# The schedule that places the next head pair's projection tasks in the attention stage's windows

A Trainium2 kernel in raw Bass, reviewed for correctness before it was run.

## The reference

~~~python
import numpy as np
import jax
import jax.numpy as jnp
def _softmax(x, axis=-1):
    return jax.nn.softmax(x, axis=axis)
def _gelu(x):
    return jax.nn.gelu(x, approximate=True)
def _silu(x):
    return jax.nn.silu(x)
def _sigmoid(x):
    return jax.nn.sigmoid(x)
def _layernorm(x, axis=-1, eps=1e-05):
    m = jnp.mean(x, axis=axis, keepdims=True)
    v = jnp.var(x, axis=axis, keepdims=True)
    return (x - m) / jnp.sqrt(v + eps)
def _scatter_add(tgt, idx, src, axis=0):
    return tgt.at[idx].add(src)
def _segment_sum(src, seg, n):
    return jax.ops.segment_sum(src, seg, n)
kernel_name = 'mk_xattn_ffn_d2_seqx_r8_b82d88'
def setup_inputs(seed: int=0):
    np.random.seed(seed)
    _w = jnp.asarray
    def _rec_inputs():
        import jax
        import jax.numpy as jnp
        _rk = jax.random.key(seed)
        x = 0.002226 + 0.9996 * jax.random.normal(jax.random.fold_in(_rk, 1), (1, 1024, 128), jnp.float32)
        _lenS = 1024 - jax.random.randint(jax.random.fold_in(_rk, 7), (1,), 0, max(1, 1024 // 4) + 1, jnp.int32)
        _lenS2 = 6404 - jax.random.randint(jax.random.fold_in(_rk, 8), (1,), 0, max(1, 6404 // 4) + 1, jnp.int32)
        _ctx_1024P = jax.random.normal(jax.random.fold_in(_rk, 11), (1, 16, 128), jnp.float32)
        _ctx_1024c = jax.random.dirichlet(jax.random.fold_in(_rk, 511), 0.3 * jnp.ones((16,), jnp.float32), (1, 6404))
        _ctx_1024t = jnp.einsum('bsk,bkd->bsd', _ctx_1024c, _ctx_1024P)
        _ctx_1024t = _ctx_1024t * jax.lax.rsqrt(jnp.mean(jnp.square(_ctx_1024t)) + 1e-12) * 0.953939
        ctx_1024 = -0.000125008 + 0.999885 * (_ctx_1024t + 0.3 * jax.random.normal(jax.random.fold_in(_rk, 611), (1, 6404, 128), jnp.float32))
        return (x, ctx_1024)
    x, ctx_1024 = _rec_inputs()
    def _L0_xattn_setup():
        import jax, jax.numpy as jnp
        import numpy as np
        EPS = 1e-05
        def layer_norm(x, g, b):
            mu = jnp.mean(x, axis=-1, keepdims=True)
            var = jnp.var(x, axis=-1, keepdims=True)
            return (x - mu) * jax.lax.rsqrt(var + EPS) * g + b
        key = jax.random.key(seed)
        ks = jax.random.split(key, 8)
        dim, heads, dim_head = (128, 16, 64)
        inner = heads * dim_head
        b, n, m = (8, 512, 64)
        s = dim ** (-0.5)
        return {'x': jax.random.normal(ks[0], (b, n, dim), jnp.float32), 'latents': jax.random.normal(ks[1], (b, m, dim), jnp.float32), 'ln_m_g': jnp.ones((dim,), jnp.float32), 'ln_m_b': jnp.zeros((dim,), jnp.float32), 'ln_l_g': jnp.ones((dim,), jnp.float32), 'ln_l_b': jnp.zeros((dim,), jnp.float32), 'Wq': jax.random.normal(ks[2], (dim, inner), jnp.float32) * s, 'Wkv': jax.random.normal(ks[3], (dim, 2 * inner), jnp.float32) * s, 'Wout': jax.random.normal(ks[4], (inner, dim), jnp.float32) * s}
    _L0_xattn_all = _L0_xattn_setup()
    _L0_xattn_in = {k: v for k, v in _L0_xattn_all.items() if k in ('ln_m_g', 'ln_m_b', 'ln_l_g', 'ln_l_b', 'Wq', 'Wkv', 'Wout')}
    del _L0_xattn_all
    def _L0_ffn_setup():
        import jax, jax.numpy as jnp
        import numpy as np
        DM = 128
        NEXPERTS = 32
        EXPERTSETS = 4
        EXPERTSIZE = 32
        BATCH, SEQ = (4, 256)
        key = jax.random.key(seed)
        k0, k1, k2, k3 = jax.random.split(key, 4)
        scale = 0.02
        x = jax.random.normal(k0, (BATCH, SEQ, DM), jnp.float32)
        controller = jax.random.normal(k1, (DM, NEXPERTS, EXPERTSETS), jnp.float32) * scale
        f1 = jax.random.normal(k2, (DM, NEXPERTS, EXPERTSETS, EXPERTSIZE), jnp.float32) * scale
        bias = jnp.zeros((NEXPERTS, EXPERTSETS, EXPERTSIZE), jnp.float32)
        f2 = jax.random.normal(k3, (NEXPERTS, EXPERTSETS, EXPERTSIZE, DM), jnp.float32) * scale
        return {'x': x, 'controller': controller, 'f1': f1, 'bias': bias, 'f2': f2}
    _L0_ffn_all = _L0_ffn_setup()
    _L0_ffn_in = {k: v for k, v in _L0_ffn_all.items() if k in ('controller', 'f1', 'bias', 'f2')}
    del _L0_ffn_all
    def _L1_xattn_setup():
        import jax, jax.numpy as jnp
        import numpy as np
        B, C_LEN, Q_LEN, D = (8, 256, 64, 128)
        key = jax.random.key(seed)
        ks = jax.random.split(key, 10)
        scale = 1.0 / np.sqrt(D)
        return {'c': jax.random.normal(ks[0], (B, C_LEN, D), dtype=jnp.float32), 'q': jax.random.normal(ks[1], (B, Q_LEN, D), dtype=jnp.float32), 'w_cq': jax.random.normal(ks[2], (D,), dtype=jnp.float32) * scale, 'b_cq': jax.random.normal(ks[3], (), dtype=jnp.float32) * scale, 'w_c': jax.random.normal(ks[4], (D,), dtype=jnp.float32) * scale, 'b_c': jax.random.normal(ks[5], (), dtype=jnp.float32) * scale, 'w_q': jax.random.normal(ks[6], (D,), dtype=jnp.float32) * scale, 'b_q': jax.random.normal(ks[7], (), dtype=jnp.float32) * scale, 'W_l': jax.random.normal(ks[8], (D, 4 * D), dtype=jnp.float32) * (1.0 / np.sqrt(4 * D)), 'b_l': jax.random.normal(ks[9], (D,), dtype=jnp.float32) * (1.0 / np.sqrt(4 * D))}
    _L1_xattn_all = _L1_xattn_setup()
    _L1_xattn_in = {k: v for k, v in _L1_xattn_all.items() if k in ('w_cq', 'b_cq', 'w_c', 'b_c', 'w_q', 'b_q', 'W_l', 'b_l')}
    del _L1_xattn_all
    def _L1_ffn_setup():
        import jax, jax.numpy as jnp
        import numpy as np
        DM, NEXPERTS, SETS, ESIZE = (128, 32, 4, 32)
        B, S = (2, 1024)
        key = jax.random.key(seed)
        ks = jax.random.split(key, 7)
        sc = 0.02
        return {'x': jax.random.normal(ks[0], (B, S, DM), jnp.float32), 'Wc': jax.random.normal(ks[1], (DM, NEXPERTS, SETS), jnp.float32) * sc, 'bc': jax.random.normal(ks[2], (NEXPERTS, SETS), jnp.float32) * sc, 'W1': jax.random.normal(ks[3], (NEXPERTS, SETS, DM, ESIZE), jnp.float32) * sc, 'b1': jax.random.normal(ks[4], (NEXPERTS, SETS, ESIZE), jnp.float32) * sc, 'W2': jax.random.normal(ks[5], (NEXPERTS, SETS, DM, ESIZE), jnp.float32) * sc, 'b2': jax.random.normal(ks[6], (NEXPERTS, SETS, DM), jnp.float32) * sc}
    _L1_ffn_all = _L1_ffn_setup()
    _L1_ffn_in = {k: v for k, v in _L1_ffn_all.items() if k in ('Wc', 'bc', 'W1', 'b1', 'W2', 'b2')}
    del _L1_ffn_all
    return {'x': x, 'ctx_1024': ctx_1024, 'L0_xattn_ln_m_g': _L0_xattn_in['ln_m_g'], 'L0_xattn_ln_m_b': _L0_xattn_in['ln_m_b'], 'L0_xattn_ln_l_g': _L0_xattn_in['ln_l_g'], 'L0_xattn_ln_l_b': _L0_xattn_in['ln_l_b'], 'L0_xattn_Wq': _L0_xattn_in['Wq'], 'L0_xattn_Wkv': _L0_xattn_in['Wkv'], 'L0_xattn_Wout': _L0_xattn_in['Wout'], 'L0_ffn_controller': _L0_ffn_in['controller'], 'L0_ffn_f1': _L0_ffn_in['f1'], 'L0_ffn_bias': _L0_ffn_in['bias'], 'L0_ffn_f2': _L0_ffn_in['f2'], 'L1_xattn_w_cq': _L1_xattn_in['w_cq'], 'L1_xattn_b_cq': _L1_xattn_in['b_cq'], 'L1_xattn_w_c': _L1_xattn_in['w_c'], 'L1_xattn_b_c': _L1_xattn_in['b_c'], 'L1_xattn_w_q': _L1_xattn_in['w_q'], 'L1_xattn_b_q': _L1_xattn_in['b_q'], 'L1_xattn_W_l': _L1_xattn_in['W_l'], 'L1_xattn_b_l': _L1_xattn_in['b_l'], 'L1_ffn_Wc': _L1_ffn_in['Wc'], 'L1_ffn_bc': _L1_ffn_in['bc'], 'L1_ffn_W1': _L1_ffn_in['W1'], 'L1_ffn_b1': _L1_ffn_in['b1'], 'L1_ffn_W2': _L1_ffn_in['W2'], 'L1_ffn_b2': _L1_ffn_in['b2']}
def reference(x, ctx_1024, L0_xattn_ln_m_g, L0_xattn_ln_m_b, L0_xattn_ln_l_g, L0_xattn_ln_l_b, L0_xattn_Wq, L0_xattn_Wkv, L0_xattn_Wout, L0_ffn_controller, L0_ffn_f1, L0_ffn_bias, L0_ffn_f2, L1_xattn_w_cq, L1_xattn_b_cq, L1_xattn_w_c, L1_xattn_b_c, L1_xattn_w_q, L1_xattn_b_q, L1_xattn_W_l, L1_xattn_b_l, L1_ffn_Wc, L1_ffn_bc, L1_ffn_W1, L1_ffn_b1, L1_ffn_W2, L1_ffn_b2):
    import jax
    import jax.numpy as jnp
    def _L0_xattn_ref(x, latents, ln_m_g, ln_m_b, ln_l_g, ln_l_b, Wq, Wkv, Wout):
        import jax, jax.numpy as jnp
        import numpy as np
        EPS = 1e-05
        def layer_norm(x, g, b):
            mu = jnp.mean(x, axis=-1, keepdims=True)
            var = jnp.var(x, axis=-1, keepdims=True)
            return (x - mu) * jax.lax.rsqrt(var + EPS) * g + b
        heads, dim_head = (16, 64)
        scale = dim_head ** (-0.5)
        x = layer_norm(x, ln_m_g, ln_m_b)
        lat = layer_norm(latents, ln_l_g, ln_l_b)
        b, m, _ = lat.shape
        q = lat @ Wq
        kv_input = jnp.concatenate([x, lat], axis=1)
        kv = kv_input @ Wkv
        k, v = jnp.split(kv, 2, axis=-1)
        def split_heads(t):
            return t.reshape(t.shape[0], t.shape[1], heads, dim_head).transpose(0, 2, 1, 3)
        q, k, v = (split_heads(q), split_heads(k), split_heads(v))
        dots = jnp.einsum('bhid,bhjd->bhij', q, k) * scale
        attn = jax.nn.softmax(dots, axis=-1)
        out = jnp.einsum('bhij,bhjd->bhid', attn, v)
        out = out.transpose(0, 2, 1, 3).reshape(b, m, heads * dim_head)
        return out @ Wout
    def _L0_ffn_ref(x, controller, f1, bias, f2):
        import jax, jax.numpy as jnp
        import numpy as np
        DM = 128
        NEXPERTS = 32
        EXPERTSETS = 4
        EXPERTSIZE = 32
        BATCH, SEQ = (4, 256)
        B, L, d = x.shape
        t = controller.shape[1]
        g = L // t
        grouped = x.reshape(B, g, t, d)
        logits = jnp.einsum('bgtd,des->bgtes', grouped, controller)
        tie = jnp.linspace(0.0, 1e-06, t, dtype=logits.dtype).reshape(t, 1, 1)
        logits = logits + tie
        perm = (logits == jnp.max(logits, axis=-3, keepdims=True)).astype(x.dtype)
        perm = jax.lax.stop_gradient(perm)
        dispatched = jnp.einsum('bgtd,bgtes->bgesd', grouped, perm)
        inner = jax.nn.relu(jnp.einsum('bgesd,desf->bgesf', dispatched, f1) + bias)
        intermediate = jnp.einsum('bgesf,esfd->bgesd', inner, f2)
        out = jnp.einsum('bgesd,bgtes->bgtd', intermediate, perm)
        return out.reshape(B, L, d)
    def _L1_xattn_ref(c, q, w_cq, b_cq, w_c, b_c, w_q, b_q, W_l, b_l):
        import jax, jax.numpy as jnp
        import numpy as np
        B, C_LEN, Q_LEN, D = (8, 256, 64, 128)
        cq = jnp.einsum('bcd,bqd,d->bcq', c, q, w_cq) + b_cq
        s = (c @ w_c + b_c)[:, :, None] + (q @ w_q + b_q)[:, None, :] + cq
        a = jax.nn.softmax(s, axis=2)
        c2q_att = jnp.einsum('bcq,bqd->bcd', a, q)
        b_att = jax.nn.softmax(jnp.max(s, axis=2), axis=1)
        q2c_att = jnp.einsum('bc,bcd->bd', b_att, c)[:, None, :]
        x = jnp.concatenate([c, c2q_att, c * c2q_att, c * q2c_att], axis=-1)
        z = x @ W_l.T + b_l
        return z
    def _L1_ffn_ref(x, Wc, bc, W1, b1, W2, b2):
        import jax, jax.numpy as jnp
        import numpy as np
        DM, NEXPERTS, SETS, ESIZE = (128, 32, 4, 32)
        B, S = (2, 1024)
        b, s, d = x.shape
        g = Wc.shape[1]
        grouped = x.reshape(b, s // g, g, d)
        logits = jnp.einsum('bntd,des->bntes', grouped, Wc) + bc
        tie = jnp.linspace(0.0, 1e-06, g, dtype=x.dtype).reshape(-1, 1, 1)
        logits = logits + tie
        perm = (logits == jnp.max(logits, axis=-3, keepdims=True)).astype(x.dtype)
        permuted = jnp.einsum('bntd,bntes->bnesd', grouped, perm)
        inner = jax.nn.relu(jnp.einsum('bnesd,esdf->bnesf', permuted, W1) + b1)
        result_permuted = jnp.einsum('bnesf,esdf->bnesd', inner, W2) + b2
        result = jnp.einsum('bnesd,bntes->bntd', result_permuted, perm)
        return result.reshape(b, s, d)
    x = x + _L0_xattn_ref(ctx_1024, _layernorm(x, axis=-1), L0_xattn_ln_m_g, L0_xattn_ln_m_b, L0_xattn_ln_l_g, L0_xattn_ln_l_b, L0_xattn_Wq, L0_xattn_Wkv, L0_xattn_Wout)
    x = x + _L0_ffn_ref(_layernorm(x, axis=-1), L0_ffn_controller, L0_ffn_f1, L0_ffn_bias, L0_ffn_f2)
    x = x + _L1_xattn_ref(_layernorm(x, axis=-1), ctx_1024, L1_xattn_w_cq, L1_xattn_b_cq, L1_xattn_w_c, L1_xattn_b_c, L1_xattn_w_q, L1_xattn_b_q, L1_xattn_W_l, L1_xattn_b_l)
    x = x + _L1_ffn_ref(_layernorm(x, axis=-1), L1_ffn_Wc, L1_ffn_bc, L1_ffn_W1, L1_ffn_b1, L1_ffn_W2, L1_ffn_b2)
    return x
_drawn_inputs = setup_inputs
def setup_inputs(seed=0):
    import zlib
    import numpy as np
    out = dict(_drawn_inputs(seed))
    spreads = {'L0_xattn_ln_m_g': (1.0, 0.2),
     'L0_xattn_ln_m_b': (0.0, 0.1),
     'L0_xattn_ln_l_g': (1.0, 0.2),
     'L0_xattn_ln_l_b': (0.0, 0.1),
     'L0_ffn_bias': (0.0, 0.8)}
    factors = {'L0_ffn_f1': 3.155,
     'L1_xattn_w_c': 4.903,
     'L1_ffn_W1': 3.681,
     'L1_ffn_b1': 8.0,
     'L1_ffn_W2': 3.024,
     'L1_ffn_b2': 2.793}
    for name, (base, spread) in spreads.items():
        noise = np.random.default_rng([zlib.crc32(name.encode()), seed]).standard_normal(out[name].shape)
        drawn = base * np.exp(spread * noise) if base else spread * noise
        out[name] = jnp.asarray(drawn.astype(out[name].dtype))
    for name, factor in factors.items():
        out[name] = (out[name] * factor).astype(out[name].dtype)
    return out
~~~

## The kernel before

This version deadlocked:

~~~text
DeadlockException: Deadlock detected!
simulate(): machine quiescent with 7 timeline(s) still parked — deadlock:
  core 0 I-1894: parked on SemWait { wait: SyncWait { sync_type: semaphore, id: 131, ant_name: Some("att_exp_done"), wait_mode: sem_ge_imm, wait_value: Some(244), wait_reg: None }, receive_overhead_ns: 8 }
  core 0 I-42128: parked on SemWait { wait: SyncWait { sync_type: semaphore, id: 130, ant_name: Some("att_scored"), wait_mode: sem_ge_imm, wait_value: Some(242), wait_reg: None }, receive_overhead_ns: 8 }
  core 0 I-42130: parked on DeviceAcquire { device: Engine { engine: Activation, component: WAIT_STAGE }, role: OTHER, parts: DeviceParts { mask: 65535, mode: 0 } }
  core 0 I-48229: parked on SemWait { wait: SyncWait { sync_type: semaphore, id: 126, ant_name: Some("att_y_copied"), wait_mode: sem_ge_imm, wait_value: Some(65), wait_reg: None }, receive_overhead_ns: 7 }
  core 0 I-48230: parked on DeviceAcquire { device: Engine { engine: DVE, component: WAIT_STAGE }, role: OTHER, parts: DeviceParts { mask: 65535, mode: 0 } }
  core 0 I-785: parked on SemWait { wait: SyncWait { sync_type: semaphore, id: 148, ant_name: Some("att_v_out0"), wait_mode: sem_ge_imm, wait_value: Some(192), wait_reg: None }, receive_overhead_ns: 0 }
  core 0 I-9500: parked on SemWait { wait: SyncWait { sync_type: semaphore, id: 164, ant_name: Some("att_v_in0"), wait_mode: sem_ge_imm, wait_value: Some(32), wait_reg: None }, receive_overhead_ns: 12 }
  Core 0: SP waits for an instruction of its own.
[cut]
~~~

Parts that the change does not touch are left out, as marked.

~~~python
import struct
from contextlib import ExitStack
import concourse.bass as bass
from concourse import mybir
F32 = mybir.dt.float32
F16 = mybir.dt.float16
BF16 = mybir.dt.bfloat16
ALU = mybir.AluOpType
ACT = mybir.ActivationFunctionType
AX = mybir.AxisListType
P = 128
TOKENS, CONTEXT, D = 1024, 6404, 128
TOKEN_TILES = TOKENS // P
CTX_TILES = CONTEXT // P
CTX_ROWS = CTX_TILES * P
TAIL = CONTEXT - CTX_ROWS
EPS = 1e-5
HEADS, DH = 16, 64
INNER = HEADS * DH
KEYS = CONTEXT + TOKENS
FULL_TILES = CTX_TILES + TOKEN_TILES
KEY_TILES = FULL_TILES + 1
LATENT_COL = CTX_TILES * P
BANK = 512
K_CHUNKS = -(-KEYS // BANK)
VCOLS = 2 * DH + 1
HALF = TOKENS // 2
PAIRS = FULL_TILES // 2
UNITS = 2 * (PAIRS + 1)
SCALE = DH ** -0.5
LIFT = 6.931471805599453 / SCALE
EXPERTS, SETS, ESIZE = 32, 4, 32
ES = EXPERTS * SETS
GROUP = EXPERTS
GROUPS = TOKENS // GROUP
TIE_STEP = 1e-6 / (GROUP - 1)
# ... lines 37 to 45 left out
class Scope(ExitStack):
# ... lines 47 to 50 left out
    def sb(self, name, shape, dtype=F32):
        return self.enter_context(self.nc.sbuf_tensor(f"{self.name}_{name}", shape, dtype))
    def ps(self, name, shape, dtype=F32):
        return self.enter_context(self.nc.psum_tensor(f"{self.name}_{name}", shape, dtype))
    def sem(self, name):
        sem = self.nc.alloc_semaphore(name=f"{self.name}_{name}")
# ... lines 57 to 101 left out
def stage_prepare(nc, pers, A):
    sc = Scope(nc, "prep", pers.whole)
    with sc:
# ... lines 105 to 110 left out
        NF = 4
        full = sc.sb("full", [P, NF, BANK])
        T = [pers.banks[:, n, :] for n in range(NF)]
        nx = NormState(sc, "nx", TOKEN_TILES)
        nl = NormState(sc, "nl", TOKEN_TILES)
        nk = NormState(sc, "nk", CTX_TILES + 1)
        x_in, w_in, g_in, tail_in = (sc.sem(n) for n in ("x_in", "w_in", "g_in", "tail_in"))
        CL = 5
        PER = CTX_TILES // CL
        ctx_in = [sc.sem(f"ctx_in{n}") for n in range(CL)]
        zeroed, ident_ready = sc.sem("zeroed"), sc.sem("ident_ready")
        vec, tile_ready, transposed = sc.sem("vec"), sc.sem("tile_ready"), sc.sem("transposed")
        full_ready, high_ready, low_ready = sc.sem("full_ready"), sc.sem("high_ready"), sc.sem("low_ready")
        w_high = sc.sem("w_high")
        w_done = sc.sem("w_done")
        X, kvh, kvl, ident = pers.X, pers.kvh, pers.kvl, pers.ident
        def tiles_of(c):
            return [t for t in range(4 * c, min(4 * c + 4, KEY_TILES))]
        def width(c):
            return min(BANK, KEYS - c * BANK)
        block = sc.enter_context(nc.Block())
        @block.sync
        def _(sp):
            sp.dma_start(X[:, :, :], A["x"][0].rearrange("(t p) d -> p t d", p=P)).then_inc(x_in, 16)
            body = A["ctx"][0, 0:CTX_ROWS, :].rearrange("(p t) d -> p t d", p=P)
            for n in range(CL):
                sp.dma_start(ctx[:, n * PER:(n + 1) * PER, :], body[:, n * PER:(n + 1) * PER, :])\
                  .then_inc(ctx_in[n], 16)
            sp.dma_start(tail[:, :], A["ctx"][0, CTX_ROWS:CONTEXT, :]).then_inc(tail_in, 16)
        @block.scalar
        def _(act):
            for n, v in enumerate((A["ln_m_g"], A["ln_m_b"], A["ln_l_g"], A["ln_l_b"])):
                act.dma_start(gains[:, n:n + 1], column(v)).then_inc(g_in, 16)
            act.dma_start(wkv[:, :], A["wkv"]).then_inc(w_in, 16)
            act.dma_start(wq[:, :], A["wq"]).then_inc(w_in, 16)
            norm_sqrt(act, nx, 0, TOKEN_TILES, 1)
            norm_sqrt(act, nl, 0, TOKEN_TILES, 1)
            for n in range(CL):
                norm_sqrt(act, nk, n * PER, (n + 1) * PER, n + 1)
                if n == CL // 2:
                    act.wait_ge(w_in, 32)
                    act.activation(pers.wk_h[:, :], wkv[:, 0:INNER], ACT.Copy).then_inc(w_high, 1)
                    act.activation(pers.wq_h[:, :], wq[:, :], ACT.Copy).then_inc(w_high, 1)
                    act.activation(pers.wv_h[:, :], wkv[:, INNER:2 * INNER], ACT.Copy).then_inc(w_high, 1)
            norm_sqrt(act, nk, CTX_TILES, CTX_TILES + 1, CL + 1, TAIL)
            act.wait_ge(g_in, 64)
            for c in range(K_CHUNKS):
                act.wait_ge(transposed, c + 1)
                if c >= NF:
                    act.wait_ge(low_ready, c - NF + 1)
                w = width(c)
                parts = []
                for t in tiles_of(c):
                    n = TAIL if t == FULL_TILES else P
                    kind = 2 if CTX_TILES <= t < FULL_TILES else 0
                    o = (t % 4) * P
                    if parts and parts[-1][2] == kind:
                        parts[-1][1] = o + n
                    else:
                        parts.append([o, o + n, kind])
                for o0, o1, kind in parts:
                    g, b = gains[:, kind:kind + 1], gains[:, kind + 1:kind + 2]
                    last = act.activation(full[:, c % NF, o0:o1], T[c % NF][:, o0:o1], ACT.Identity, bias=b, scale=g)
                    if o1 == w:
                        last.then_inc(full_ready, 1)
                    last = act.activation(kvh[:, c * BANK + o0:c * BANK + o1], T[c % NF][:, o0:o1], ACT.Identity,
                                          bias=b, scale=g)
                    if o1 == w:
                        last.then_inc(high_ready, 1)
        @block.gpsimd
        def _(pool):
            pool.memset(ident[:, :], 0.0).then_inc(zeroed, 1)
            pool.wait_ge(zeroed, 1)
            pool.affine_select(out=ident[:, :], in_=ident[:, :], compare_op=ALU.not_equal, fill=1.0, base=0,
                               pattern=[[-1, P]], channel_multiplier=1).then_inc(ident_ready, 1)
            pool.wait_ge(w_high, 3)
            pool.tensor_tensor(pers.wk_l[:, :], wkv[:, 0:INNER], pers.wk_h[:, :], op=ALU.subtract).then_inc(w_done, 1)
            pool.tensor_tensor(pers.wq_l[:, :], wq[:, :], pers.wq_h[:, :], op=ALU.subtract).then_inc(w_done, 1)
            pool.tensor_tensor(pers.wv_l[:, :], wkv[:, INNER:2 * INNER], pers.wv_h[:, :], op=ALU.subtract)\
                .then_inc(w_done, 1)
        @block.vector
        def _(dve):
            steps = Steps(dve, vec)
            dve.wait_ge(x_in, 16)
            for t in range(TOKEN_TILES):
                last = dve.bn_stats(nx.stats[:, t, :], X[:, t, :])
            steps.link(last)
            norm_moments(dve, steps, nx, 0, TOKEN_TILES)
            norm_rstd(dve, steps, nx, 0, TOKEN_TILES, 1)
            for t in range(TOKEN_TILES):
                last = normalize(dve, lat[:, t, :], X[:, t, :], nx, t)
            steps.link(last)
            for t in range(TOKEN_TILES):
                last = dve.bn_stats(nl.stats[:, t, :], lat[:, t, :])
            steps.link(last)
            norm_moments(dve, steps, nl, 0, TOKEN_TILES)
            norm_rstd(dve, steps, nl, 0, TOKEN_TILES, 1)
            for n in range(CL):
                dve.wait_ge(ctx_in[n], 16)
                for t in range(n * PER, (n + 1) * PER):
                    last = dve.bn_stats(nk.stats[:, t, :], ctx[:, t, :])
                steps.link(last)
                norm_moments(dve, steps, nk, n * PER, (n + 1) * PER)
            dve.wait_ge(tail_in, 16)
            steps.link(dve.bn_stats(nk.stats[0:TAIL, CTX_TILES, :], tail[:, :]))
            norm_moments(dve, steps, nk, CTX_TILES, CTX_TILES + 1, TAIL)
            norm_rstd(dve, steps, nk, 0, CTX_TILES, CL)
            norm_rstd(dve, steps, nk, CTX_TILES, CTX_TILES + 1, CL + 1, TAIL)
            def low_parts(c):
                dve.wait_ge(full_ready, c + 1)
                dve.wait_ge(high_ready, c + 1)
                k = slice(c * BANK, c * BANK + width(c))
                dve.tensor_tensor(kvl[:, k], full[:, c % NF, 0:width(c)], kvh[:, k], op=ALU.subtract)\
                   .then_inc(low_ready, 1)
            for c in range(K_CHUNKS):
                for t in tiles_of(c):
                    if t < CTX_TILES:
                        i = normalize(dve, ctx[:, t, :], ctx[:, t, :], nk, t)
                    elif t < FULL_TILES:
                        i = normalize(dve, lat[:, t - CTX_TILES, :], lat[:, t - CTX_TILES, :], nl, t - CTX_TILES)
                    else:
                        i = normalize(dve, tail[:, :], tail[:, :], nk, CTX_TILES, TAIL)
                    i.then_inc(tile_ready, 1)
                if c >= 2:
                    low_parts(c - 2)
            low_parts(K_CHUNKS - 2)
            low_parts(K_CHUNKS - 1)
        @block.tensor
        def _(pe):
            pe.wait_ge(ident_ready, 1)
            for c in range(K_CHUNKS):
                if c >= NF:
                    pe.wait_ge(high_ready, c - NF + 1)
                for t in tiles_of(c):
                    pe.wait_ge(tile_ready, t + 1)
                    n = TAIL if t == FULL_TILES else P
                    src = ctx[:, t, :] if t < CTX_TILES else lat[:, t - CTX_TILES, :] if t < FULL_TILES else tail[:, :]
                    last = pe.transpose(T[c % NF][:, (t % 4) * P:(t % 4) * P + n], src, ident[0:n, 0:n])
                last.then_inc(transposed, 1)
def stage_attention(nc, pers, A):
    sc = Scope(nc, "att", pers.whole)
    with sc:
        kc = sc.sb("kc", [P, 2, KEY_TILES * P], F16)
        kd = sc.sb("kd", [P, 2, KEY_TILES * P], F16)
        v = sc.sb("v", [P, 2, KEY_TILES, VCOLS], F16)
        qc = sc.sb("qc", [P, 2, TOKENS], F16)
        qd = sc.sb("qd", [P, 2, TOKENS], F16)
        NP, NL = 3, 3
        prob = [sc.sb(f"prob{n}", [P, 2 * BANK]) for n in range(NP)]
        prob_low = [sc.sb(f"prob_low{n}", [P, 2 * BANK], F16) for n in range(NL)]
        NR = 2
        stage_h = [sc.sb(f"stage_h{n}", [P, BANK], F16) for n in range(NR)]
        stage_l = [sc.sb(f"stage_l{n}", [P, BANK], F16) for n in range(NR)]
        stage_v = [sc.sb(f"stage_v{n}", [P, 2, 4, VCOLS], F16) for n in range(NR)]
        part = sc.sb("part", [P, TOKEN_TILES, K_CHUNKS])
        top = sc.sb("top", [P, TOKEN_TILES], F16)
        ident_h = sc.sb("ident_h", [P, P], F16)
        rden = sc.sb("rden", [P, 4])
        zeros = sc.sb("zeros", [P, 4 * (DH + 1)], F16)
        warm = sc.sb("warm", [1, 1])
        spare = sc.sb("spare", [P, 10])
        k_high = nc.dram_tensor("k_high", (INNER, KEYS), F16, kind="Internal").ap()
        k_low = nc.dram_tensor("k_low", (INNER, KEYS), F16, kind="Internal").ap()
        q_high = nc.dram_tensor("q_high", (INNER, TOKENS), F16, kind="Internal").ap()
        q_low = nc.dram_tensor("q_low", (INNER, TOKENS), F16, kind="Internal").ap()
        v_all = nc.dram_tensor("v_all", (HEADS * P, KEY_TILES * VCOLS), F16, kind="Internal").ap()
        S = [pers.banks[:, n, :] for n in range(3)]
        X = [pers.banks[:, 3 + n, :] for n in range(4)]
        Y = X[0]
        O = pers.banks[:, 7, 0:4 * (DH + 1)]
        names = ("y_ready y_copied y_split constants filled scored exp_done low_split high_done low_done "
                 "max_scored max_taken top_ready top_spread top_placed inverted normalized tail_ready v_ready kd_ready ident_ready").split()
        s = {n: sc.sem(n) for n in names}
        (y_ready, y_copied, y_split, constants, filled, scored, exp_done, low_split, high_done, low_done,
         max_scored, max_taken, top_ready, top_spread, top_placed, inverted, normalized, tail_ready,
         v_ready, kd_ready, ident_ready) = (s[n] for n in names)
        kq_out = [sc.sem(f"kq_out{n}") for n in range(NR)]
        v_out = [sc.sem(f"v_out{n}") for n in range(NR)]
        NF = 8
        first_out = [sc.sem(f"first_out{n}") for n in range(NF)]
        first_copied, first_high = sc.sem("first_copied"), sc.sem("first_high")
        k_in, q_in, v_in = ([sc.sem(f"{n}_in{e}") for e in range(2)] for n in "kqv")
        kvh, kvl, ident, att = pers.kvh, pers.kvl, pers.ident, pers.att
        FIRST_BANKS = [S[0], S[1], S[2], X[1]]
        FIRST_FULL = [att[:, n, 0:BANK] for n in range(NF)]
        parts = part[:, :, :].rearrange("p j c -> p (j c)")
        FIRST_LOW = [att[:, n, BANK:BANK + BANK // 2].bitcast(F16) for n in range(NF)]
        EXP0, HIGH0, LOW0, SPLIT0, NORM0, OUT0 = 2, 3, 3, 3, 1, 32
        MEAN_PAIR = struct.unpack('f', struct.pack('2e', 1.0 / DH, 1.0 / DH))[0]
        SIDE = PAIRS + 1
        LAST = UNITS - 1
        SLOTS = TOKEN_TILES * K_CHUNKS
        PERIODS, OFFSET = UNITS // 2, 12
        HALF_TILES, HEAD_TILES = 2 * PAIRS + 1, 2 * (2 * PAIRS + 1)
        WINDOW = SLOTS // PERIODS
        Q_TASKS, KQ_TASKS = 2, 2 + K_CHUNKS
        V_TASKS = -(-KEY_TILES // 4)
        TASKS = KQ_TASKS + V_TASKS
        BACK_AT, FRONT_AT = 13, 27
        KQ_AT = sorted([*range(0, PERIODS, 2), 9, 19])
        V_AT = [w for w in range(22) if w % 3 != 2 and w != BACK_AT]
        EARLY = WINDOW * (PERIODS - OFFSET)
        FIRST_ORDER = [(j, c) for c in range(K_CHUNKS) for j in range(4)]
        FIRST_ORDER += [(4, c) for c in range(EARLY - len(FIRST_ORDER))]
        def dyn(i, size=1):
            return slice(i, i + size)
        def kwidth(c):
            return min(BANK, KEYS - c * BANK)
        def task_at(e, w):
            if e:
                return KQ_TASKS + V_AT.index(w) if w in V_AT else None
            return KQ_AT.index(w) if w in KQ_AT else None
        def twidth(n):
            return BANK if n < Q_TASKS else kwidth(n - Q_TASKS)
        def vtiles(n):
            g = n - KQ_TASKS
            return list(range(4 * g, min(4 * g + 4, KEY_TILES)))
        def full_tiles(n):
            return sum(t < FULL_TILES for t in vtiles(n))
        def window_at(b, e, w):
            k = (w - OFFSET) % PERIODS
            return (b, e, k) if w < OFFSET else (b + 1, 1 - e, k)
        def place(b, g, i=0):
            return b * HEAD_TILES + g // SIDE * HALF_TILES + 2 * (g % SIDE) + i
        def tiles(g):
            p = g % SIDE
            return list(enumerate((2 * p, 2 * p + 1) if p < PAIRS else (FULL_TILES,)))
        def unit_of(n):
            b, x = divmod(n, HEAD_TILES)
            h, y = divmod(x, HALF_TILES)
            return b, h * SIDE + y // 2, y % 2
        def first_place(n):
            if n < Q_TASKS:
                return qc[:, 0, n * BANK:(n + 1) * BANK]
            return kc[:, 0, (n - Q_TASKS) * BANK:(n - Q_TASKS) * BANK + twidth(n)]
        block = sc.enter_context(nc.Block())
        @block.sync
        def _(sp):
            def rows(b):
                return slice(b * DH, (b + 1) * DH)
            def write_kq(i, n, high, low, high_out, low_out):
                sp.wait_ge(y_split, i * TASKS + n + 1)
                r, w = slice(i * P, (i + 1) * P), twidth(n)
                if n < Q_TASKS:
                    oh, ol = (d[r, n * BANK:n * BANK + w] for d in (q_high, q_low))
                else:
                    c = (n - Q_TASKS) * BANK
                    oh, ol = (d[r, c:c + w] for d in (k_high, k_low))
                sp.dma_start(oh, high[:, 0:w]).then_inc(high_out, 16)
                sp.dma_start(ol, low[:, 0:w]).then_inc(low_out, 16)
            def write_v(i, n):
                sp.wait_ge(y_split, i * TASKS + n + 1)
                r, tt = (n - KQ_TASKS) % NR, vtiles(n)
                w = full_tiles(n)
                c = slice(tt[0] * VCOLS, (tt[0] + w) * VCOLS)
                o = v_all[2 * i * P:(2 * i + 2) * P, c].rearrange("(a p) c -> p a c", p=P)
                sp.dma_start(o, stage_v[r][:, :, 0:w, :].rearrange("p a t c -> p a (t c)")).then_inc(v_out[r], 16)
                if w < len(tt):
                    c = slice(FULL_TILES * VCOLS, KEY_TILES * VCOLS)
                    for a in range(2):
                        o = v_all[(2 * i + a) * P:(2 * i + a) * P + TAIL, c]
                        sp.dma_start(o, stage_v[r][0:TAIL, a, w, :]).then_inc(v_out[r], 16)
            def v_writes(i, r):
                tasks = [n for n in range(KQ_TASKS, TASKS) if (n - KQ_TASKS) % NR == r]
                return OUT0 + 16 * (i - 1) * sum(1 if full_tiles(n) == len(vtiles(n)) else 3 for n in tasks)
            def kq_writes(i, r):
                return OUT0 + 32 * (i - 1) * len(range(r, KQ_TASKS, NR))
            def load_kq(m):
                e = m % 2
                sp.dma_start(kc[0:DH, e, 0:KEYS], k_high[rows(m), :]).then_inc(k_in[e], 16)
                sp.dma_start(kc[DH:P, e, 0:KEYS], k_high[rows(m), :]).then_inc(k_in[e], 16)
                sp.dma_start(qc[0:DH, e, :], q_high[rows(m), :]).then_inc(q_in[e], 16)
                sp.dma_start(qc[DH:P, e, :], q_low[rows(m), :]).then_inc(q_in[e], 16)
                sp.dma_start(qd[DH:P, e, :], q_high[rows(m), :]).then_inc(q_in[e], 16)
                sp.dma_start(kd[DH:P, e, 0:KEYS], k_low[rows(m), :]).then_inc(k_in[e], 16)
            def load_v(m):
                e, whole = m % 2, FULL_TILES * VCOLS
                sp.dma_start(v[:, e, 0:FULL_TILES, :].rearrange("p t c -> p (t c)"),
                             v_all[m * P:(m + 1) * P, 0:whole]).then_inc(v_in[e], 16)
                sp.dma_start(v[0:TAIL, e, FULL_TILES, :], v_all[m * P:m * P + TAIL, whole:KEY_TILES * VCOLS])\
                  .then_inc(v_in[e], 16)
            for n in range(KQ_TASKS):
                write_kq(0, n, first_place(n), FIRST_LOW[n % NF], first_high, first_out[n % NF])
            sp.wait_ge(first_high, 16 * KQ_TASKS)
            for r in range(NF):
                sp.wait_ge(first_out[r], 16 * len(range(r, KQ_TASKS, NF)))
            half = KEYS // 2
            sp.dma_start(qc[DH:P, 0, :], q_low[rows(0), :]).then_inc(q_in[0], 16)
            sp.dma_start(qd[DH:P, 0, 0:HALF], q_high[rows(0), 0:HALF]).then_inc(q_in[0], 16)
            sp.dma_start(qd[DH:P, 0, HALF:TOKENS], q_high[rows(0), HALF:TOKENS]).then_inc(q_in[0], 16)
            sp.dma_start(kc[DH:P, 0, 0:half], k_high[rows(0), 0:half]).then_inc(k_in[0], 16)
            sp.dma_start(kc[DH:P, 0, half:KEYS], k_high[rows(0), half:KEYS]).then_inc(k_in[0], 16)
            sp.dma_start(kd[DH:P, 0, 0:KEYS], k_low[rows(0), :]).then_inc(k_in[0], 16)
            for b in range(HEADS):
                i, e = divmod(b, 2)
                projecting = i + 1 < HEADS // 2
                for w in range(PERIODS):
                    if w == 0 and b + 1 < HEADS:
                        if b:
                            sp.wait_ge(scored, b * HEAD_TILES)
                        if b and e:
                            for r in range(NR):
                                sp.wait_ge(kq_out[r], kq_writes(i + 2, r))
                        load_kq(b + 1)
                        if b and not e:
                            sp.wait_ge(low_done, LOW0 + b * UNITS)
                            load_v(b + 1)
                    if projecting:
                        n = task_at(e, w)
                        if n is not None and n < KQ_TASKS:
                            r = n % NR
                            write_kq(i + 1, n, stage_h[r], stage_l[r], kq_out[r], kq_out[r])
                        elif n is not None:
                            write_v(i + 1, n)
                        if e and w == V_AT[-1] + 1:
                            for r in range(NR):
                                sp.wait_ge(v_out[r], v_writes(i + 2, r))
                            sp.wait_ge(low_done, LOW0 + b * UNITS)
                            load_v(b + 1)
        @block.gpsimd
        def _(pool):
            def first_low(n):
                pool.wait_ge(y_copied, n + 1)
                full = FIRST_FULL[n % NF]
                if n < KQ_TASKS:
                    w = twidth(n)
                    if n >= NF:
                        pool.wait_ge(first_out[n % NF], 16 * (n // NF))
                    pool.tensor_tensor(FIRST_LOW[n % NF][:, 0:w], full[:, 0:w], first_place(n), op=ALU.subtract)\
                        .then_inc(y_split, 1)
                    return
                t0, w = vtiles(n)[0], full_tiles(n)
                for a in range(2):
                    y = full[:, 0:w * P].rearrange("p (t a d) -> p a t d", a=2, d=DH)[:, a, :, :]
                    last = pool.tensor_tensor(v[:, a, t0:t0 + w, DH + 1:VCOLS], y, v[:, a, t0:t0 + w, 0:DH],
                                              op=ALU.subtract)
                if w < len(vtiles(n)):
                    last.then_inc(tail_ready, 1)
                    pool.wait_ge(tail_ready, 1)
                    y = full[0:TAIL, w * P:(w + 1) * P].rearrange("p (a d) -> p a d", d=DH)
                    last = pool.tensor_tensor(v[0:TAIL, :, FULL_TILES, DH + 1:VCOLS], y,
                                              v[0:TAIL, :, FULL_TILES, 0:DH], op=ALU.subtract)
                last.then_inc(y_split, 1)
            pool.memset(kd[0:DH, 1, 0:KEYS].bitcast(F32), MEAN_PAIR).then_inc(filled, 1)
            pool.wait_ge(filled, 1)
            for n in range(Q_TASKS):
                first_low(n)
            pool.memset(v[:, :, FULL_TILES, :], 0.0).then_inc(filled, 1)
            pool.wait_ge(filled, 2)
            pool.memset(v[0:TAIL, :, FULL_TILES, DH:DH + 1], 1.0).then_inc(v_ready, 1)
            pool.wait_ge(v_ready, 1)
            pool.memset(v[:, :, 0:FULL_TILES, DH:DH + 1], 1.0).then_inc(v_ready, 1)
            for n in range(Q_TASKS, TASKS):
                if n == KQ_TASKS:
                    pool.wait_ge(v_ready, 2)
                first_low(n)
            for r in range(NR):
                pool.memset(stage_v[r][:, :, :, :], 1.0).then_inc(v_ready, 1)
            def head(b):
                for g in range(UNITS):
                    pool.wait_ge(exp_done, EXP0 + place(b, g) + len(tiles(g)))
                    pool.wait_ge(low_done, LOW0 + b * UNITS + g - 2)
                    if g % SIDE == 0:
                        pool.wait_ge(low_split, SPLIT0 + b * UNITS + g)
                    w = BANK if g % SIDE == PAIRS else 2 * BANK
                    p = prob[g % NP][:, :]
                    if g % SIDE == PAIRS:
                        pool.wait_ge(low_split, SPLIT0 + b * UNITS + g)
                    pool.tensor_tensor(prob_low[g % NL][:, 0:w], p[:, 0:w], p.bitcast(BF16)[:, 1:2 * w:2],
                                       op=ALU.subtract).then_inc(low_split, 1)
            for b in range(HEADS):
                head(b)
        @block.tensor
        def _(pe):
            def project_kq(i, n, out):
                wh, wl = (pers.wq_h, pers.wq_l) if n < Q_TASKS else (pers.wk_h, pers.wk_l)
                wh, wl = wh[:, dyn(i * P, P)], wl[:, dyn(i * P, P)]
                c = LATENT_COL + n * BANK if n < Q_TASKS else (n - Q_TASKS) * BANK
                r, o = slice(c, c + twidth(n)), out[:, 0:twidth(n)]
                pe.matmul(o, wh, kvh[:, r], start=True, stop=False)
                pe.matmul(o, wh, kvl[:, r], start=False, stop=False)
                pe.matmul(o, wl, kvh[:, r], start=False, stop=True).then_inc(y_ready, 1)
            def project_v(i, n, out):
                wh, wl = pers.wv_h[:, dyn(i * P, P)], pers.wv_l[:, dyn(i * P, P)]
                for x, t in enumerate(vtiles(n)):
                    k = TAIL if t == FULL_TILES else P
                    o = out[0:k, x * P:(x + 1) * P]
                    th, tl = kvh[:, t * P:t * P + k], kvl[:, t * P:t * P + k]
                    pe.matmul(o, th, wh, start=True, stop=False)
                    pe.matmul(o, th, wl, start=False, stop=False)
                    last = pe.matmul(o, tl, wh, start=False, stop=True)
                last.then_inc(y_ready, 1)
            def project(i, n, out):
                if n < KQ_TASKS:
                    project_kq(i, n, out)
                else:
                    project_v(i, n, out)
            def window(m, e, k, turn):
                if k == 0:
                    pe.wait_ge(q_in[e], 48 * (turn + 1))
                    pe.wait_ge(k_in[e], 48 * (turn + 1))
# ... lines 512 to 527 left out
            def score(n):
                b, g, i = unit_of(n)
                e, h, t = b % 2, g // SIDE, tiles(g)[i][1]
                if g % SIDE == 0 and i == 0:
                    pe.wait_ge(top_placed, 2 * b + h + 1)
                pe.wait_ge(exp_done, EXP0 + n - 2)
# ... lines 534 to 540 left out
            def clear_sums(b, e, g, turn):
                if g == 0 and turn:
                    pe.wait_ge(v_in[e], 32 * turn)
                elif g == 0:
# ... lines 545 to 569 left out
            def side(b, e, w, with_max, projecting, i):
                n = task_at(e, w) if projecting else None
                m, _, k = window_at(b, e, w)
                if n is not None:
                    pe.wait_ge(max_taken, 2 + m * SLOTS + WINDOW * k + 2)
                    project(i + 1, n, Y)
                elif w == BACK_AT or (w == FRONT_AT and with_max):
                    if with_max:
                        pe.wait_ge(max_taken, 2 + m * SLOTS + WINDOW * k + 2)
                    spread_top(b if w == BACK_AT else b + 1, 1 if w == BACK_AT else 0)
            def side_read(b, e, w, projecting, i):
                n = task_at(e, w) if projecting else None
                if n is not None:
                    pe.wait_ge(y_split, (i + 1) * TASKS + n + 1)
                elif w == BACK_AT:
                    pe.wait_ge(top_placed, 2 * b + 2)
                elif w == FRONT_AT:
# ... lines 587 to 666 left out
        def _(act):
# ... lines 668 to 670 left out
            def copy_v(i, n, src):
                r = (n - KQ_TASKS) % NR
                act.wait_ge(y_ready, i * TASKS + n + 1)
                if i == 1 and n < KQ_TASKS + NR:
                    act.wait_ge(v_ready, 2 + NR)
                act.wait_ge(v_out[r], OUT0 + 16 * ((i - 1) * len(range(r, V_TASKS, NR)) + (n - KQ_TASKS) // NR)
# ... lines 677 to 703 left out
            def head(b, e, with_max, projecting, i):
                for g in range(UNITS):
                    w = g // 2
                    for x, _ in tiles(g):
# ... lines 708 to 712 left out
                        elif n is not None:
                            copy_task(i + 1, n)
                        elif w == BACK_AT:
                            place_top(b, e, 1)
                        elif w == FRONT_AT and with_max:
                            place_top(b + 1, 1 - e, 0)
            act.wait_ge(constants, 1)
# ... lines 720 to 751 left out
        def _(dve):
# ... lines 753 to 772 left out
            def take(m, k, pair):
                n = WINDOW * k + 2 * pair
                dve.wait_ge(max_scored, m * SLOTS + n + 2)
                if (n + 1) % K_CHUNKS and (n + 2) % K_CHUNKS:
                    dve.tensor_reduce(parts[:, n:n + 2], pers.banks[:, 3 + 2 * pair:5 + 2 * pair, :], axis=AX.X, op=ALU.max)\
                       .then_inc(max_taken, 2)
# ... lines 779 to 826 left out
def stage_attention_out(nc, pers, A):
    sc = Scope(nc, "wout", pers.whole)
    KT = HEADS * DH // P
    with sc:
        wout = sc.sb("w", [P, KT, D])
        att_t = [sc.sb(f"att_t{n}", [P, KT, P]) for n in range(2)]
        T = [pers.banks[:, 2 * n:2 * n + 2, :].rearrange("p b (k q) -> p (b k) q", q=P) for n in range(2)]
        Y = [pers.banks[:, 4 + n, 0:D] for n in range(2)]
# ... lines 835 to 884 left out
def stage_experts(nc, pers, A, name, layer, out=None, ahead=None):
    sc = Scope(nc, name, pers.whole)
    second = layer == 1
    W = P // GROUP
    with sc:
# ... lines 890 to 911 left out
        NB = 8
        B = [pers.banks[:, i, :] for i in range(NB)]
# ... lines 914 to 989 left out
        def _(dve):
# ... lines 991 to 1001 left out
            H = GROUPS // 2
# ... lines 1003 to 1119 left out
def stage_cross(nc, pers, A):
    sc = Scope(nc, "cross", pers.whole)
    QT = CTX_TILES + 1
    QC = -(-CONTEXT // BANK)
    PIECES = -(-QC // 2)
    AHEAD = 3
    SCORED_BY = QC - 1 - AHEAD
    APPLY_LAG = 2
    with sc:
# ... lines 1129 to 1141 left out
        NPT = 3
# ... lines 1143 to 1168 left out
        B = [pers.banks[:, i, :] for i in range(8)]
# ... lines 1170 to 1206 left out
        def _(act):
# ... lines 1208 to 1235 left out
            for i in range(TOKEN_TILES):
                for k in range(QC):
                    if k % 2 == 0 and k // 2 + 1 < PIECES:
                        exponents(i, k // 2 + 1)
                    if k == QC - 1 and i + 1 < TOKEN_TILES:
                        exponents(i + 1, 0)
                    act.wait_ge(s["probs_t"], i * QC + k + 1)
# ... lines 1243 to 1254 left out
        def _(dve):
# ... lines 1256 to 1276 left out
            def store_chunk(i, k):
                x = i * QC + k
                dve.wait_ge(s["scored"], x + 1)
                if k == 0 and i >= 2:
                    dve.wait_ge(s["probs_t"], (i - 1) * QC)
                dve.tensor_scalar(scores[:, i % 2, k * BANK:k * BANK + width(k)], B[x % 3][:, 0:width(k)], 0.0, None,
# ... lines 1283 to 1309 left out
            for i in range(TOKEN_TILES):
                for k in range(QC):
# ... lines 1312 to 1316 left out
                    split_chunk(i, k)
                    if k == APPLY_LAG and i:
                        finish_tile(i - 1)
            finish_tile(TOKEN_TILES - 1)
# ... lines 1321 to 1343 left out
        def _(pe):
# ... lines 1345 to 1380 left out
            def apply(i, k):
                x = i * QC + k
                if k == 0 and i >= 2:
                    pe.wait_ge(s["applied_read"], i - 1)
                pe.wait_ge(s["probs_split"], x + 1)
# ... lines 1386 to 1493 left out
_INS = ["x", "ctx_1024", "L0_xattn_ln_m_g", "L0_xattn_ln_m_b", "L0_xattn_ln_l_g", "L0_xattn_ln_l_b", "L0_xattn_Wq",
# ... lines 1495 to 1497 left out
def kernel(**inputs):
# ... lines 1499 to 1504 left out
    for name in _INS:
# ... lines 1506 to 1509 left out
        args[name] = nc.dram_tensor(f"in_{name}", a.shape, _mybir.dt.from_np(a.dtype), kind="ExternalInput").ap()
    out = nc.dram_tensor("out", (1, TOKENS, D), F32, kind="ExternalOutput").ap()
# ... lines 1512 to 1515 left out
~~~

## The change

While the attention stage works on one pair of heads, it projects keys, queries and values for the next pair, one task per window. Key and query tasks run during the even head and value tasks during the odd head, each through the PSUM bank `Y`. The change extends the list of windows open to value tasks, still skipping every third window and the one in which the back half's maxima are spread. The aim is that all value tasks of a pair are projected, staged to DRAM and reloaded before the next even head starts.

~~~diff
--- before.py
+++ after.py
@@ -307,9 +307,9 @@
         V_TASKS = -(-KEY_TILES // 4)
         TASKS = KQ_TASKS + V_TASKS
         BACK_AT, FRONT_AT = 13, 27
         KQ_AT = sorted([*range(0, PERIODS, 2), 9, 19])
-        V_AT = [w for w in range(22) if w % 3 != 2 and w != BACK_AT]
+        V_AT = [w for w in range(23) if w % 3 != 2 and w != BACK_AT]
         EARLY = WINDOW * (PERIODS - OFFSET)
         FIRST_ORDER = [(j, c) for c in range(K_CHUNKS) for j in range(4)]
         FIRST_ORDER += [(4, c) for c in range(EARLY - len(FIRST_ORDER))]
         def dyn(i, size=1):
~~~

## The check

The check is the build for the chip, then a run in the instruction-level simulator with its race detector on. The run must end, and the outputs must be finite and agree with the reference within bounds. The ways it can end:

A. it passes
B. a data race: two accesses to the same memory (SBUF, PSUM or DRAM) that nothing orders, a PSUM bank conflict among them
C. a semaphore race: a wait that different increments can meet, or an increment or clear that is not ordered with a wait and can change what the wait sees
D. deadlock or hang: instructions wait on each other for ever, whether the build finds the cycle, the simulator stops, or the run times out
E. NaN or inf turns up in an output or on the way
F. wrong values: finite, but they differ from the reference by more than the check allows
G. a read of memory that was never written or still holds another tile's data, or an access out of bounds
H. the build refuses the kernel: no space, an operand or instruction that the hardware rules do not allow, or a check of the builder such as low-precision accumulation
I. the chip stops the program with an error

## The review, before the run

**Constants.** `CONTEXT` 6404 gives `CTX_TILES` 50 and `TAIL` 4. `KEYS` is 7428, `FULL_TILES` 58, `KEY_TILES` 59, `K_CHUNKS` 15 and `PAIRS` 29. It follows that `UNITS` is 60, `PERIODS` 30, `SLOTS` 120 and `WINDOW` 4. `V_TASKS` is 15, `KQ_TASKS` 17 and `TASKS` 32.

**Tasks against windows.** The old `V_AT` is 0, 1, 3, 4, 6, 7, 9, 10, 12, 15, 16, 18, 19, 21. That is 14 windows for 15 tasks, so task 31 was never issued. The new range adds 22 (22 % 3 is 1), which makes 15. `KQ_AT` has 15 even windows plus 9 and 19, which is 17. Neither list holds 13 or 27, so `BACK_AT` and `FRONT_AT` stay free.

**The old deadlock.** Task 31 is the one with the tail (tiles 56, 57, 58) and uses slot 0 with three DMAs. `v_writes(2, 0)` is 32 + 16·(7 + 3) = 192, the value SP was parked on. Without task 31, `load_v(2)` was never issued. PE then parked on `v_in0` at 32, and the ACT, Pool and DVE waits follow from that. The new list supplies exactly the missing 48. Slot 1 needs 32 + 16·7 = 144 and already had it.

**Later counts.** `y_ready`, `y_copied` and `y_split` are waited for as `i * TASKS + n + 1`. With 32 tasks per pair these stay in step; with 31 they would have drifted even past the first stall.

**SP order.** `w == V_AT[-1] + 1` moves from 22 to 23, which exists (`PERIODS` is 30) and comes after `write_v` of task 31 at 22. The `low_done` wait there, `LOW0 + b * UNITS`, covers all of head b−1, the last reader of that half of `v`. PE needs the load only at the next head's first apply. No cycle over the staging slot: of SP's value writes, task 31 needs only slot 0's previous write, task 29 at window 19.

**PSUM bank `Y`.** Window 22 maps to k = 10 of head b+1. `side` waits for `max_taken` past that window's first pair, so banks 3 and 4 are drained before `project` writes bank 3. `side_read` holds PE for `y_split` before the bank is scored into again. Window 22 already carries a key task in even heads, so its position is not new.

**Accumulation in `project_v`.** Tile groups share a bank but run one after another, each finishing before the next `start=True`. By the Trainium skill's PSUM page, a start clears written-bits and not data, so finished tiles survive.

**`stage_v` and DRAM.** Successive tasks alternate slots. SP waits for the full sum on both `v_out` semaphores before reading `v_all`. That is the safe form under the skill's DMA page, where partial counts prove nothing. Tail rows of `v` beyond `TAIL` are zeroed for both halves at the start.

**Already exercised.** The old run got through heads 0 and 1 and began scoring head 2. That covers both spreads, the first projections and the key/query reloads. The build also accepted the operands.

**Least trusted place.** The least trusted place is `copy_v`'s wait, `OUT0 + 16 * ((i - 1) * len(range(r, V_TASKS, NR)) + (n - KQ_TASKS) // NR`, which continues on a line not shown. Slot 0 receives ten DMAs per pair for eight tasks. The wait therefore needs two more increments per earlier pair, or from i = 2 it passes 32 too early and `stage_v[0]` can be overwritten in flight. The expression is still open at the cut, so another term follows, and `v_writes` already counts three for that task.

The ACT and DVE tail paths for task 31 are also hidden and had not run in the staged form. They must touch only four rows of tile 58. The initial path's `w < len(vtiles(n))` branch treats the tail that way.

**Remaining risk.** Heads 2 to 15, the output projection, both expert layers and the cross stage lie beyond the old stall. The diff leaves their code alone. Expert selection by equality with a maximum is sensitive to precision, but the fp16 high/low splits are unchanged.

Chances: A 70%, B 8%, C 3%, D 7%, E 1%, F 7%, G 2%, H 1%, I 1%.

Forecast: A.

## The result

The version passed the check. It also gave the right result on a Trainium2 chip.

## Why

**What the change had to supply.** `V_TASKS` is 15 and `KQ_TASKS` 17, so `TASKS` is 32. The old `V_AT` had 14 entries, so `task_at` returned at most 17 + 13 = 30 and task 31 was never issued. The new range adds window 22 (22 % 3 is 1) and gives 15. Nothing else changed, and the deadlock went away, so these two runs decide the cause.

**The old stall in code order.** During head 1, SP comes to `if e and w == V_AT[-1] + 1` and waits on `v_out[0]`. `v_writes(2, 0)` asks for 32 + 16·(7 + 3) = 192, the value in the dump. The missing 48 come from task 31, whose three DMAs only SP itself could issue. That fits "SP waits for an instruction of its own". `load_v(2)` stands after that wait. PE, at the start of head 2, waits in `pe.wait_ge(v_in[e], 32 * turn)` for 32. The Pool wait at 244 is head 2's third unit, 2 + 240 + 2.

**SP's order now.** `write_v` for task 31 is issued at window 22 and the wait falls at window 23, both inside `PERIODS` = 30. `sp.wait_ge(low_done, LOW0 + b * UNITS)` keeps `load_v(2)` from overwriting `v[:, 0]` before all 60 units of head 0 are counted.

**Counts.** Waits of the form `i * TASKS + n + 1` assume 32 increments per pair. With 31, `y_ready` would have reached only 64 at the first task of pair 2, where 65 is the form's value. A repair that only lowered `v_writes` would have left those counts one short (not run).

**Bank `Y`.** For b = 1, window 22 maps to k = 10 of head 2. PE waits for `max_taken` 2 + 240 + 40 + 2 = 284 before `project` writes the bank. `side_read` then waits for `y_split` before PE goes on.

**Staging buffers.** The printed part of `copy_v`'s wait counts eight DMAs per pair in slot 0, where ten are issued. Taken alone, it would ask for 176 at the third value task of pair 2, where 208 means the earlier DMA has landed. The pair's first task is covered anyway: SP waited for 192 before `load_v(2)`, and PE waits for that load. The expression runs on past the cut, and no race was reported.

**Small slips (none run).** Dropping `w != BACK_AT` also gives 15 windows. At window 13 of an odd head that still projects, `side` would then take the projection branch and skip `spread_top`. The back half's `top_placed` wait, `2 * b + h + 1`, would lose its producer. Widening to `range(25)` would admit window 24 and a sixteenth task with an empty `vtiles`. `range(24)` changes nothing, since 23 % 3 is 2.

**Not settled.** The rest of `copy_v`'s wait and the ACT and DVE tail copies are not visible. That they hold rests on the passing run. The source of the starting 32 on `v_out` is not visible either; the 192 only shows that the waits assume it.

## On a chip

On a chip up to 16 DMA engines finish their parts of a transfer independently, and the Trainium skill's page "DMA: Bandwidth & Descriptors" warns that a count shared by DMAs in flight proves nothing until the full sum. SP waits for the full `v_writes` sum before `load_v`, and the one chip run gave the right result. That run does not cover every timing.

## The review in hindsight

The forecast was right. The step that decided it was counting the windows, 14 against 15 tasks, and then matching the gap to the dump: "Task 31 is the one with the tail", three DMAs in slot 0, 32 + 16·(7 + 3) = 192. That showed the stall and its cure were the same number. Following window 22 through `task_at`, `side`, `side_read` and SP's moved wait covered the printed places where a new entry could have collided.

One point was imprecise. On `copy_v` the review said that without a further term "from i = 2 it passes 32 too early and `stage_v[0]` can be overwritten in flight". The threshold would be 32 too low, but the first value task of pair 2 is still ordered by SP's full `v_out` wait, `load_v` and PE's `v_in` wait. The exposure would begin with the next task in that slot. The review rightly left the place open, because the line is cut, and it did not change the forecast.

## What to carry to other kernels

When a table assigns work to time slots, count its entries against the number of tasks before reading anything else: one missing entry can show up far away as a semaphore wait nobody can meet. Match the parked value in a deadlock dump to the task that would have supplied the difference. When a slot is added, check that it is not reserved by another branch, that the trailing wait still falls inside the loop, and that tasks which issue several DMAs are counted as such in every wait.
